# Tensor-engine warm-up on a zeroed operand in two bursts, and a re-timed split of weight units into high and low parts across the first and shared steps

A Trainium2 kernel in raw Bass, reviewed for correctness before it was run.

## The reference

~~~python
import numpy as np
import jax
import jax.numpy as jnp
def _softmax(x, axis=-1):
    return jax.nn.softmax(x, axis=axis)
def _gelu(x):
    return jax.nn.gelu(x, approximate=True)
def _silu(x):
    return jax.nn.silu(x)
def _sigmoid(x):
    return jax.nn.sigmoid(x)
def _layernorm(x, axis=-1, eps=1e-05):
    m = jnp.mean(x, axis=axis, keepdims=True)
    v = jnp.var(x, axis=axis, keepdims=True)
    return (x - m) / jnp.sqrt(v + eps)
def _scatter_add(tgt, idx, src, axis=0):
    return tgt.at[idx].add(src)
def _segment_sum(src, seg, n):
    return jax.ops.segment_sum(src, seg, n)
kernel_name = 'mk_flamingo_gated_d1_seqx_r8_3665f5'
def setup_inputs(seed: int=0):
    np.random.seed(seed)
    _w = jnp.asarray
    def _rec_inputs():
        import jax
        import jax.numpy as jnp
        _rk = jax.random.key(seed)
        x = -0.000125 + 0.9999 * jax.random.normal(jax.random.fold_in(_rk, 1), (4, 256, 256), jnp.float32)
        _lenS = 256 - jax.random.randint(jax.random.fold_in(_rk, 7), (4,), 0, max(1, 256 // 4) + 1, jnp.int32)
        _lenS2 = 256 - jax.random.randint(jax.random.fold_in(_rk, 8), (4,), 0, max(1, 256 // 4) + 1, jnp.int32)
        itok_BxS_13_99985 = jax.random.randint(jax.random.fold_in(_rk, 11), (4, 256), 13, 99986, jnp.int32)
        _ctx_2048P = jax.random.normal(jax.random.fold_in(_rk, 12), (4, 16, 256), jnp.float32)
        _ctx_2048c = jax.random.dirichlet(jax.random.fold_in(_rk, 512), 0.3 * jnp.ones((16,), jnp.float32), (4, 256))
        _ctx_2048t = jnp.einsum('bsk,bkd->bsd', _ctx_2048c, _ctx_2048P)
        _ctx_2048t = _ctx_2048t * jax.lax.rsqrt(jnp.mean(jnp.square(_ctx_2048t)) + 1e-12) * 0.953939
        ctx_2048 = 6.82029e-06 + 0.0200006 * (_ctx_2048t + 0.3 * jax.random.normal(jax.random.fold_in(_rk, 612), (4, 256, 256), jnp.float32))
        _g = jax.random.normal(jax.random.fold_in(_rk, 9001), (2, 1), jnp.float32)
        _g = jnp.sign(_g) * jnp.maximum(jnp.abs(_g), 1.0) + (_g == 0) * 1.0
        g_xattn = _g[0]
        g_ffn = _g[1]
        return (x, itok_BxS_13_99985, ctx_2048, g_xattn, g_ffn)
    x, itok_BxS_13_99985, ctx_2048, g_xattn, g_ffn = _rec_inputs()
    def _L0_xattn_setup():
        import jax, jax.numpy as jnp
        import numpy as np
        B, S, D = (4, 512, 256)
        E = 4
        F = 1024 // E
        VOCAB = 12500
        key = jax.random.key(seed)
        k1, k2, k3, k4, k5 = jax.random.split(key, 5)
        hidden_states = jax.random.normal(k1, (B, S, D), dtype=jnp.float32)
        token_ids = jax.random.randint(k2, (B, S), 0, VOCAB, dtype=jnp.int64)
        Wg = jax.random.normal(k3, (E, F, D), dtype=jnp.float32) * 0.02
        Wu = jax.random.normal(k4, (E, F, D), dtype=jnp.float32) * 0.02
        Wd = jax.random.normal(k5, (E, D, F), dtype=jnp.float32) * 0.02
        return {'hidden_states': hidden_states, 'token_ids': token_ids, 'Wg': Wg, 'Wu': Wu, 'Wd': Wd}
    _L0_xattn_all = _L0_xattn_setup()
    _L0_xattn_in = {k: v for k, v in _L0_xattn_all.items() if k in ()}
    del _L0_xattn_all
    def _L0_ffn_setup():
        import jax, jax.numpy as jnp
        import numpy as np
        B, S, H = (4, 256, 256)
        E, I, IS = (16, 176, 704)
        TOP_K = 4
        NORM_TOPK_PROB = False
        def _routing_weights(x, router_w):
            logits = x @ router_w.T
            probs = jax.nn.softmax(logits.astype(jnp.float32), axis=-1)
            vals, idx = jax.lax.top_k(probs, TOP_K)
            if NORM_TOPK_PROB:
                vals = vals / jnp.sum(vals, axis=-1, keepdims=True)
            T = x.shape[0]
            w_dense = jnp.zeros((T, probs.shape[-1]), probs.dtype)
            w_dense = w_dense.at[jnp.arange(T)[:, None], idx].set(vals)
            return w_dense.astype(x.dtype)
        def _moe_experts(x, gate_w, up_w, down_w, w_dense):
            def body(acc, ew):
                gw, uw, dw, w = ew
                h = jax.nn.silu(x @ gw.T) * (x @ uw.T)
                return (acc + w[:, None] * (h @ dw.T), None)
            acc, _ = jax.lax.scan(body, jnp.zeros_like(x), (gate_w, up_w, down_w, w_dense.T))
            return acc
        key = jax.random.key(seed)
        ks = jax.random.split(key, 9)
        s = 0.02
        return {'hidden_states': jax.random.normal(ks[0], (B, S, H), jnp.float32), 'router_w': jax.random.normal(ks[1], (E, H), jnp.float32) * s, 'gate_w': jax.random.normal(ks[2], (E, I, H), jnp.float32) * s, 'up_w': jax.random.normal(ks[3], (E, I, H), jnp.float32) * s, 'down_w': jax.random.normal(ks[4], (E, H, I), jnp.float32) * s, 'shared_gate_w': jax.random.normal(ks[5], (IS, H), jnp.float32) * s, 'shared_up_w': jax.random.normal(ks[6], (IS, H), jnp.float32) * s, 'shared_down_w': jax.random.normal(ks[7], (H, IS), jnp.float32) * s, 'se_gate_w': jax.random.normal(ks[8], (1, H), jnp.float32) * s}
    _L0_ffn_all = _L0_ffn_setup()
    _L0_ffn_in = {k: v for k, v in _L0_ffn_all.items() if k in ('router_w', 'gate_w', 'up_w', 'down_w', 'shared_gate_w', 'shared_up_w', 'shared_down_w', 'se_gate_w')}
    del _L0_ffn_all
    return {'x': x, 'itok_BxS_13_99985': itok_BxS_13_99985, 'ctx_2048': ctx_2048, 'g_xattn': g_xattn, 'g_ffn': g_ffn, 'L0_ffn_router_w': _L0_ffn_in['router_w'], 'L0_ffn_gate_w': _L0_ffn_in['gate_w'], 'L0_ffn_up_w': _L0_ffn_in['up_w'], 'L0_ffn_down_w': _L0_ffn_in['down_w'], 'L0_ffn_shared_gate_w': _L0_ffn_in['shared_gate_w'], 'L0_ffn_shared_up_w': _L0_ffn_in['shared_up_w'], 'L0_ffn_shared_down_w': _L0_ffn_in['shared_down_w'], 'L0_ffn_se_gate_w': _L0_ffn_in['se_gate_w']}
def reference(x, itok_BxS_13_99985, ctx_2048, g_xattn, g_ffn, L0_ffn_router_w, L0_ffn_gate_w, L0_ffn_up_w, L0_ffn_down_w, L0_ffn_shared_gate_w, L0_ffn_shared_up_w, L0_ffn_shared_down_w, L0_ffn_se_gate_w):
    import jax
    import jax.numpy as jnp
    def _L0_xattn_ref(hidden_states, token_ids, Wg, Wu, Wd):
        import jax, jax.numpy as jnp
        import numpy as np
        B, S, D = (4, 512, 256)
        E = 4
        F = 1024 // E
        VOCAB = 12500
        tokens_per_expert = VOCAB // E
        tid = jnp.clip(token_ids, 0, VOCAB - 1)
        expert_ids = jnp.minimum(tid // tokens_per_expert, E - 1)
        out = jnp.zeros_like(hidden_states)
        for e in range(E):
            g = jax.nn.silu(jnp.einsum('bsd,fd->bsf', hidden_states, Wg[e]))
            u = jnp.einsum('bsd,fd->bsf', hidden_states, Wu[e])
            y = jnp.einsum('bsf,df->bsd', g * u, Wd[e])
            out = jnp.where((expert_ids == e)[..., None], y, out)
        return out
    def _L0_ffn_ref(hidden_states, router_w, gate_w, up_w, down_w, shared_gate_w, shared_up_w, shared_down_w, se_gate_w):
        import jax, jax.numpy as jnp
        import numpy as np
        B, S, H = (4, 256, 256)
        E, I, IS = (16, 176, 704)
        TOP_K = 4
        NORM_TOPK_PROB = False
        def _routing_weights(x, router_w):
            logits = x @ router_w.T
            probs = jax.nn.softmax(logits.astype(jnp.float32), axis=-1)
            vals, idx = jax.lax.top_k(probs, TOP_K)
            if NORM_TOPK_PROB:
                vals = vals / jnp.sum(vals, axis=-1, keepdims=True)
            T = x.shape[0]
            w_dense = jnp.zeros((T, probs.shape[-1]), probs.dtype)
            w_dense = w_dense.at[jnp.arange(T)[:, None], idx].set(vals)
            return w_dense.astype(x.dtype)
        def _moe_experts(x, gate_w, up_w, down_w, w_dense):
            def body(acc, ew):
                gw, uw, dw, w = ew
                h = jax.nn.silu(x @ gw.T) * (x @ uw.T)
                return (acc + w[:, None] * (h @ dw.T), None)
            acc, _ = jax.lax.scan(body, jnp.zeros_like(x), (gate_w, up_w, down_w, w_dense.T))
            return acc
        b, s, h = hidden_states.shape
        x = hidden_states.reshape(-1, h)
        w_dense = _routing_weights(x, router_w)
        moe_out = _moe_experts(x, gate_w, up_w, down_w, w_dense)
        shared = jax.nn.silu(x @ shared_gate_w.T) * (x @ shared_up_w.T) @ shared_down_w.T
        shared = jax.nn.sigmoid(x @ se_gate_w.T) * shared
        return (moe_out + shared).reshape(b, s, h)
    x = x + jnp.tanh(g_xattn[0]) * _L0_xattn_ref(_layernorm(x, axis=-1), itok_BxS_13_99985, ctx_2048, ctx_2048, ctx_2048)
    x = x + jnp.tanh(g_ffn[0]) * _L0_ffn_ref(_layernorm(x, axis=-1), L0_ffn_router_w, L0_ffn_gate_w, L0_ffn_up_w, L0_ffn_down_w, L0_ffn_shared_gate_w, L0_ffn_shared_up_w, L0_ffn_shared_down_w, L0_ffn_se_gate_w)
    return x
_drawn_inputs = setup_inputs
def setup_inputs(seed=0):
    import zlib
    import numpy as np
    out = dict(_drawn_inputs(seed))
    spreads = {}
    factors = {'L0_ffn_router_w': 8.0,
     'L0_ffn_gate_w': 8.0,
     'L0_ffn_up_w': 8.0,
     'L0_ffn_down_w': 8.0,
     'L0_ffn_shared_gate_w': 4.228,
     'L0_ffn_shared_up_w': 4.207,
     'L0_ffn_shared_down_w': 4.196,
     'L0_ffn_se_gate_w': 8.0}
    for name, (base, spread) in spreads.items():
        noise = np.random.default_rng([zlib.crc32(name.encode()), seed]).standard_normal(out[name].shape)
        drawn = base * np.exp(spread * noise) if base else spread * noise
        out[name] = jnp.asarray(drawn.astype(out[name].dtype))
    for name, factor in factors.items():
        out[name] = (out[name] * factor).astype(out[name].dtype)
    return out
~~~

## The kernel before

This version passed the check below.

Parts that the change does not touch are left out, as marked.

~~~python
from contextlib import ExitStack
import concourse.bass as bass
from concourse import mybir
P = 128
D = 256
KD = D // P
NT = 8
TOK = NT * P
E1, E2, TOPK = 4, 16, 4
I2 = 176
IB = I2 - P
LO = 64
CH = 4
CA = CH - 1
T1 = NT + E1 - 1
T2 = (TOPK * TOK + E2 * (P - 1)) // P
J1, J2 = T1 + 1, T2 + 1
BEFORE = NT // 2
N2 = T1 + CA * NT + BEFORE
N3 = N2 + T2
N = N3 + NT - BEFORE
GB = T1 + NT
YB = T1 + NT + BEFORE
LATE = E2 - TOPK + 1
G = 4
EARLY = G + NT
RING = 8
S1 = 6
WARM = 20
VOCAB = 12500
EPS = 1e-5
NZ = E2 + 2
GU, DA, DB1, DB2 = 0, 4 * 2 * I2, 4 * 2 * I2 + 2 * D, 4 * 2 * I2 + 3 * D
SLOT = 4 * 2 * I2 + 4 * D
RAW = 2 * 2 * I2 + 2 * D
SB = 2
SHARED_SLOT = [12, 13, 14, 16]
ALU = mybir.AluOpType
ACT = mybir.ActivationFunctionType
AX = mybir.AxisListType
F32 = mybir.dt.float32
F32R = mybir.dt.float32r
I32 = mybir.dt.int32
C_TRI, C_ONE, C_IOTA, C_ROW1, C_ROW2 = 0, P, 2 * P, 3 * P, 3 * P + NT
C_BEFORE = C_ROW2 + TOPK * NT
C_THR = C_BEFORE + E2 * E2
C_START = C_THR + S1
C_END = C_START + J2
R_RANK, R_TOT, R_INV = 160, 288, 432
def f32(ap):
    return ap.bitcast(F32)
def moe_kernel(nc, x, tok, gates, ctx_w, units, router, const_a, const_b, out):
    xn_d = nc.dram_tensor("xn_d", (TOK, D), F32).ap()
    y_d = nc.dram_tensor("y_d", ((TOPK * NT + T2) * P, D), F32).ap()
    with ExitStack() as ctx:
# ... lines 56 to 58 left out
        ctx.enter_context(nc.sbuf_tensor("arena", [P, total // 4], F32))
# ... lines 60 to 68 left out
        W = sb("W", [P, E2 + 1, SLOT], F32R)
        stage = sb("stage", [P, SB, RAW])
        xT = sb("xT", [P, NT, 2, KD * P], F32R)
        xs = sb("xs", [P, NT, D])
        xg = sb("xg", [P, G, D])
# ... lines 74 to 107 left out
        cb = tmp("cb", [P, C_END])
        cr = tmp("cr", [P, 2, P], F32R)
        oh = tmp("oh", [P, TOPK, NT * E2])
        best = tmp("best", [P, NT, 8])
# ... lines 112 to 136 left out
        def bank(name):
            return ctx.enter_context(nc.psum_tensor(name, [P, 512], F32))
        psR = bank("psR")
        psX = bank("psX")
        psG = [bank(f"psG{i}") for i in range(2)]
        psH = [bank(f"psH{i}") for i in range(2)]
        psYb = [bank(f"psY{i}") for i in range(2)]
        def psY(y):
            return psYb[y % 2][:, 0:D]
        def sem(name):
            return ctx.enter_context(nc.semaphore(name))
        s_tok, s_cb, s_gate, s_ca, s_rw = (sem(n) for n in ("tok_in", "const_b_in", "gates_in", "const_a_in", "router_in"))
        s_stage = [sem(f"stage_in{i}") for i in range(SB)]
        s_x = [sem(f"token_tile_in{i}") for i in range(NT)]
        s_cr = sem("routing_consts_rounded")
        s_rwhi, s_rwlo = sem("router_hi"), sem("router_lo")
        s_whi, s_wlo, s_wlo_pool = sem("unit_hi"), sem("unit_lo"), sem("unit_lo_by_pool")
        s_tanh = sem("tanh_done")
        s_v = sem("vector_chain")
        s_sel, s_rank = sem("selection_ready"), sem("ranks_done")
        s_ab, s_inv = sem("one_hots_ready"), sem("inverse_step_done")
        s_idx, s_pairs = sem("token_order_ready"), sem("first_moe_steps_ready")
        s_half, s_var, s_rstd = sem("exponent_set"), sem("variance_ready"), sem("rstd_ready")
        s_shift, s_shift2 = sem("shift_ready"), sem("second_shift_ready")
        s_xs = [sem(f"residual_started{i}") for i in range(NT)]
        s_xn1, s_xn = sem("first_normed"), sem("second_normed")
        s_xnd = sem("normed_stored")
        s_zero = sem("packed_gap_zeroed")
        s_started, s_count = sem("experts_started"), sem("started_experts_counted")
        s_idx2, s_et = sem("sorted_rows_known"), sem("tile_experts_ready")
        s_early = [sem(f"early_rows_in{i}") for i in range(EARLY)]
        s_gath = [sem(f"sorted_rows_in{i}") for i in range(RING)]
        s_scat = [sem(f"y_scattered{i}") for i in range(4)]
        s_fin = [sem(f"results_in{i}") for i in range(NT)]
        s_out = sem("out_stored")
        s_xt, s_xhi, s_xlo = sem("x_transposed"), sem("xT_hi"), sem("xT_lo")
        s_mm1, s_act, s_hid = sem("inner_done"), sem("silu_done"), sem("hidden_ready")
        s_ht, s_hthi, s_htlo = sem("hidden_transposed"), sem("hT_hi"), sem("hT_lo")
        s_mm2 = sem("outer_done")
        s_yacc = sem("outer_added")
        s_ysb = sem("y_copied")
        s_lgt, s_sub, s_exp = sem("logits_done"), sem("logits_shifted"), sem("exp_done")
        s_diag, s_sum = sem("diagonals_ready"), sem("results_summed")
        s_comb = sem("combined")
        block = ctx.enter_context(nc.Block())
        NU = 2 + CH + E2
        def second(n):
            return N2 <= n < N3
        def shared_step(n):
            s = n - T1 if n < N2 else n - T1 - T2
            return (s % CA, s // CA) if s < CA * NT else (CA, s - CA * NT)
        def y_group(n):
            if n < T1:
                return n
            if second(n):
                return YB + n - N2
            c, t = shared_step(n)
            return T1 + t if c < CA else T1 + NT + t + (T2 if n >= N3 else 0)
        def y_edges(n):
            if n < T1 or second(n):
                return True, True
            c, _ = shared_step(n)
            return c in (0, CA), c >= CA - 1
        def x_group(n):
            if n < T1:
                return n
            return GB + n - N2 if second(n) else T1 + shared_step(n)[1]
        def x_slot(g):
            if g < T1:
                return NT - 3 + g % 3
            return g - T1 if g < GB else (g - GB) % 2
        def x_at(n):
            if n == 0:
                return [1, 2]
            if n < GB - 2:
                return [n + 2]
            return [GB + n + 2 - N2] if second(n + 2) else []
        def last_use(g):
            before = [n for n in range(N3) if x_group(n) < g and x_slot(x_group(n)) == x_slot(g)]
            return max(before) if before else None
        def wait_y_read(eng, y):
            if YB <= y < YB + T2:
                eng.wait_ge(s_ysb, y - YB + 1)
            else:
                eng.wait_ge(s_yacc, y + 1 - (T2 if y > YB else 0))
        def rows_of(j):
            if j < EARLY:
                return xn[:, j - G, :] if j >= G else xg[:, j, :]
            i = (j - EARLY) % RING
            return xg[:, i, :] if i < G else f32(xT[:, 2 + (i - G) // 2, (i - G) % 2, :])
        def rows_sem(j):
            return (s_early[j], 16) if j < EARLY else (s_gath[(j - EARLY) % RING], 16 * ((j - EARLY) // RING + 1))
        RANKS_AT, INVERSE_AT = 10, 15
        SPLIT_AT = {-1: [0, 1, 2], 1: [3], 4: [4], 7: [5], 10: [6], T1: [7], T1 + 2: [8], T1 + 4: [9], T1 + 6: [10],
                    T1 + 8: [11], T1 + 11: [12], T1 + 14: [13], T1 + 17: [14], T1 + 20: [15], T1 + 23: [16],
                    T1 + 24: [17], T1 + 26: [18]}
        POOL_LO = [0, 2, 3, 4, 5, 6, 7, 8, 9, 10, 11, 12, 13, 14, 15]
        HI_AT = {N2 + 6 * i + m + (1 if i < 2 else 2): (2 + CH + LATE + i, m) for i in range(TOPK - 1) for m in range(3)}
        LO_AT = {n + 3: part for n, part in HI_AT.items()}
        def wait_unit(eng, u):
            if u in POOL_LO:
                eng.wait_ge(s_wlo_pool, POOL_LO.index(u) + 1)
            else:
                eng.wait_ge(s_wlo, u - sum(p < u for p in POOL_LO) + 1)
        def unit_slot(u):
            return SHARED_SLOT[u - 2] if u < 2 + CH else u - 2 - CH
        BY_PE = range(1, NT, 2)
        def mid(ap, n, m):
            return ap.rearrange("p (o m) -> p o m", o=1).to_broadcast([P, n, m])
        def last(ap, n, m):
            return ap.rearrange("p (n o) -> p n o", o=1).to_broadcast([P, n, m])
        def lo_parts(u):
            st = stage[:, u % SB, :]
            if u < 2:
                w = cw[:, 2 * u:2 * u + 2, :, :]
                return [(w[:, :, 1, :], w[:, :, 0, :], st[:, 0:2 * KD * D].rearrange("p (e n) -> p e n", e=2))]
            w, g = W[:, unit_slot(u), :], KD * 2 * I2
            return [(w[:, g:2 * g], w[:, 0:g], st[:, 0:g]),
                    (w[:, DA + D:DA + 2 * D], w[:, DA:DA + D], st[:, g:g + D]),
                    (w[0:IB, DB2:DB2 + D], w[0:IB, DB1:DB1 + D], st[0:IB, g + D:RAW])]
        def wait_slot_free(eng, u):
            slot = unit_slot(u)
            if u < 2 + CH:
                return
            if slot in (8, 9):
# ... lines 262 to 269 left out
        def _(sp):
            def load_unit(u):
                if u >= SB:
                    wait_unit(sp, u - SB)
                if u < 2:
                    sp.dma_start(stage[:, u, 0:2 * KD * D], ctx_w[u]).then_inc(s_stage[u % SB], 16)
                else:
                    sp.dma_start(stage[:, u % SB, :], units[u - 2]).then_inc(s_stage[u % SB], 16)
            sp.dma_start(tsb[:, :], tok).then_inc(s_tok, 16)
# ... lines 279 to 291 left out
        def _(pool):
# ... lines 293 to 302 left out
            def gather_sorted(j):
                if j >= EARLY + RING:
                    pool.wait_ge(s_xt, GB + j - RING + 1)
                elif j >= EARLY + G:
                    pool.wait_ge(s_mm1, N2)
                elif j >= EARLY:
                    pool.wait_ge(s_xt, GB + j - EARLY + 1)
                pool.indirect_dma_start(rows_of(j), None, xn_d, bass.IndirectOffsetOnAxis(ap=gidx2[:, j:j + 1], axis=0)).then_inc(rows_sem(j)[0], 16)
            def scatter(j):
                pool.wait_ge(s_ysb, j + 1)
                pool.indirect_dma_start(y_d, bass.IndirectOffsetOnAxis(ap=didx[:, j:j + 1], axis=0), ysb[:, j % 4, :], None).then_inc(s_scat[j % 4], 16)
            pool.memset(half[:, :], -0.5).then_inc(s_half, 1)
            pool.wait_ge(s_half, 1)
            split_lo(0)
            pool.wait_ge(s_idx, 1)
            for t in range(NT // 2):
                gather_tokens(t)
            rsqrt(0, 0)
            rsqrt(0, 1)
            gather_tokens(4)
            gather_tokens(5)
            rsqrt(0, 2)
            gather_tokens(6)
            gather_tokens(7)
            rsqrt(0, 3)
            split_lo(2)
            rsqrt(0, 4)
            rsqrt(0, 5)
            split_lo(3)
            rsqrt(0, 6)
            rsqrt(0, 7)
            for n in range(T1 + INVERSE_AT + 2 * TOPK):
                if 0 <= n - E1 - 1 < NT:
                    rsqrt(1, n - E1 - 1)
                for u in SPLIT_AT.get(n, []):
                    if u in POOL_LO and n > 1:
                        split_lo(u)
            pool.wait_ge(s_idx2, 1)
            pool.wait_ge(s_xnd, 16 * NT)
            pool.wait_ge(s_xt, GB)
            for j in range(EARLY):
                gather_sorted(j)
            for j in range(T2 + 4):
                if j < G:
                    gather_sorted(EARLY + j)
                    gather_sorted(EARLY + G + j)
                if EARLY + RING <= j + RING < T2:
                    gather_sorted(j + RING)
                if j >= 4:
                    scatter(j - 4)
            for t in range(NT):
                pool.wait_ge(s_comb, t + 1)
                pool.indirect_dma_start(out, bass.IndirectOffsetOnAxis(ap=gidx[:, t:t + 1], axis=0), xs[:, t, :], None).then_inc(s_out, 16)
            pool.wait_ge(s_out, 16 * NT)
        @block.scalar
        def _(a):
            def split_hi(u, parts=(0, 1, 2)):
                st, g = stage[:, u % SB, :], KD * 2 * I2
                if parts[0] == 0:
                    a.wait_ge(s_stage[u % SB], 16 * (u // SB + 1))
                    wait_slot_free(a, u)
                if u < 2:
# ... lines 365 to 373 left out
            def x_hi(g):
                a.wait_ge(s_xt, g + 1)
                if last_use(g) is not None:
                    a.wait_ge(s_mm1, last_use(g) + 1)
                a.activation(xT[:, x_slot(g), 0, :], psX[:, 0:D], ACT.Copy).then_inc(s_xhi, 1)
            def silu(n):
                width = D if n < T1 else I2
                a.wait_ge(s_mm1, n + 1)
                if n >= 2:
                    a.wait_ge(s_hid, n - 1)
                a.activation(act[:, n % 2, 0:width], psG[n % 2][:, 0:width], ACT.Silu).then_inc(s_act, 1)
            def hT_hi(n):
                a.wait_ge(s_ht, n + 1)
# ... lines 387 to 389 left out
                if n < T1:
                    hi = hT[:, u, 0:4, :].rearrange("p (k h) n -> p k h n", h=2)[:, :, 0, :]
                    a.activation(hi, psH[u][:, 0:D].rearrange("p (k n) -> p k n", k=KD), ACT.Copy).then_inc(s_hthi, 1)
                else:
                    a.activation(hT[:, u, 0, :], psH[u][:, 0:P], ACT.Copy)
                    a.activation(hT[0:IB, u, 4, :], psH[u][0:IB, P:2 * P], ACT.Copy).then_inc(s_hthi, 1)
# ... lines 396 to 404 left out
            def y_out(j):
                a.wait_ge(s_mm2, N2 + j + 1)
                if j >= 4:
                    a.wait_ge(s_scat[j % 4], 16 * (j // 4))
                a.activation(ysb[:, j % 4, :], psY(YB + j), ACT.Copy).then_inc(s_ysb, 1)
            a.wait_ge(s_cb, 16)
            a.activation(act[:, 0, 0:1], cb[:, 0:1], ACT.Silu)
            a.activation(cr[:, :, :].rearrange("p a n -> p (a n)"), cb[:, 0:2 * P], ACT.Copy).then_inc(s_cr, 1)
            a.wait_ge(s_gate, 16)
            a.activation(tg[:, :], gsb[:, :], ACT.Tanh).then_inc(s_tanh, 1)
            a.wait_ge(s_rw, 16)
            a.activation(rw[:, 0, :], rraw[:, :, :].rearrange("p k n -> p (k n)"), ACT.Copy).then_inc(s_rwhi, 1)
            split_hi(0)
            split_hi(1)
            split_hi(2)
            first_norm(0)
            x_hi(0)
            first_norm(1)
            first_norm(2)
            for n in range(N + 2):
                if n < N:
                    silu(n)
                if 1 <= n <= N:
                    hT_hi(n - 1)
                for g in x_at(n):
                    x_hi(g)
                if n < T1 - 3:
                    first_norm(n + 3)
                if n < NT:
                    a.wait_ge(s_x[n], 16)
                    a.dma_start(xs[:, n, :], xn[:, n, :]).then_inc(s_xs[n], 16)
                if 0 <= n - E1 - 4 < NT:
                    t = n - E1 - 4
                    a.wait_ge(s_shift2, t + 1)
                    a.activation(xn[:, t, :], xs[:, t, :], ACT.Identity, bias=shift[:, 1, t:t + 1], scale=rstd[:, 1, t:t + 1]).then_inc(s_xn, 1)
                    a.wait_ge(s_xn, t + 1)
                    a.dma_start(xn_d[t * P:(t + 1) * P, :], xn[:, t, :]).then_inc(s_xnd, 16)
                if n == T1 + NT - 1:
                    a.wait_ge(s_sub, 1)
                    a.activation(pr[:, :, :], lg[:, :, :], ACT.Exp).then_inc(s_exp, 1)
                if second(n - 2):
                    y_out(n - 2 - N2)
                for u in SPLIT_AT.get(n, []):
                    split_hi(u)
                if n in HI_AT:
                    u, m = HI_AT[n]
                    split_hi(u, (m,))
            a.wait_ge(s_mm2, N3)
            for q, t in enumerate(BY_PE):
                if q >= 2:
                    a.wait_ge(s_sum, q - 1)
                for k in range(TOPK):
                    ins = a.activation(diag[:, q % 2, k, :], ident, ACT.Copy, scale=wk[:, k, t:t + 1])
                ins.then_inc(s_diag, 1)
        @block.tensor
        def _(pe):
            W1 = {}
            def x_transpose(g):
                if g < T1:
                    pe.wait_ge(s_xn1, g + 1)
                    src = xg[:, g % G, :]
                elif g < GB:
                    pe.wait_ge(s_xn, g - T1 + 1)
                    src = xn[:, g - T1, :]
                else:
                    j = g - GB
                    pe.wait_ge(*rows_sem(j))
                    src = rows_of(j)
                if g >= 1:
                    pe.wait_ge(s_xlo, g)
                pe.transpose(psX[:, 0:P], src[:, 0:P], ident)
                pe.transpose(psX[:, P:D], src[:, P:D], ident).then_inc(s_xt, 1)
            def weights(n, rows, first, count):
                if n < T1:
                    return cw[0:rows, bass.ds(W1[n], 1), :, :].rearrange("p o h n -> p (o h n)")[:, first:first + count]
                if not second(n):
                    return W[0:rows, SHARED_SLOT[shared_step(n)[0]], first:first + count]
                return W[0:rows, bass.ds(W1[n], 1), first:first + count].rearrange("p o n -> p (o n)")
            def load_expert(n):
                if n < T1:
                    W1[n] = pe.value_load(tile1[0:1, 0, n:n + 1], min_val=0, max_val=E1 - 1)
                elif second(n):
                    j = n - N2
                    W1[n] = pe.value_load(etile[0:1, j:j + 1], min_val=0, max_val=E2 - 1)
            def inner(n):
                if n >= T1 and not second(n):
                    c, t = shared_step(n)
                    if t == 0:
                        wait_unit(pe, 2 + c)
                if second(n):
                    j = n - N2
                    if j == 0:
                        for u in (POOL_LO[-1], 2 + CH + LATE - 1):
                            wait_unit(pe, u)
                    if j % NT == 0 and 1 <= j // NT < TOPK:
                        wait_unit(pe, 2 + CH + LATE + j // NT - 1)
                if n < N2 or n == N3 - 1:
                    pe.wait_ge(s_xlo, x_group(n) + 1)
                hi, lo, width = (0, KD * D, D) if n < T1 else (0, KD * 2 * I2, 2 * I2)
                o, slot = psG[n % 2][:, 0:width], x_slot(x_group(n))
                for k in range(KD):
                    b = slice(k * P, (k + 1) * P)
                    whi = weights(n, P, hi + k * width, width)
                    pe.matmul(o, xT[:, slot, 0, b], whi, start=(k == 0), stop=False)
                    pe.matmul(o, xT[:, slot, 1, b], whi, start=False, stop=False)
                    mm = pe.matmul(o, xT[:, slot, 0, b], weights(n, P, lo + k * width, width), start=False, stop=(k == KD - 1))
                mm.then_inc(s_mm1, 1)
            def transpose(n):
                u, width = n % 2, D if n < T1 else I2
                pe.wait_ge(s_hid, n + 1)
                pe.transpose(psH[u][:, 0:P], hid[:, u, 0:P], ident)
                pe.transpose(psH[u][0:width - P, P:2 * P], hid[:, u, P:width], ident).then_inc(s_ht, 1)
            def outer(n):
                pe.wait_ge(s_htlo, n + 1)
                (start, stop), y, u = y_edges(n), y_group(n), n % 2
                if start and y >= 2:
                    wait_y_read(pe, y - 2)
                o = psY(y)
# ... lines 523 to 530 left out
                R = LO + IB
# ... lines 532 to 536 left out
                pe.matmul(o, hT[0:IB, u, 4, :], weights(n, IB, DB2, D), start=False, stop=stop).then_inc(s_mm2, 1)
            tri, one = cr[:, 0, :], cr[:, 1, :]
            def ranks(e, totals, w):
                n = NT * e
                pe.matmul(psR[:, R_RANK:R_RANK + n], tri, sel[:, 0:n], start=True, stop=False, skip_group_check=True)
                for t in range(NT - 1):
                    m = NT - 1 - t
                    pe.matmul(psR[:, R_RANK + (t + 1) * e:R_RANK + n].rearrange("p (m e) -> p m e", e=e), one,
                              sel[:, t * e:(t + 1) * e].rearrange("p (o e) -> p o e", o=1).to_broadcast([P, m, e]),
                              start=False, stop=(t == NT - 2), skip_group_check=True)
                pe.matmul(psR[:, R_TOT:R_TOT + w], one, totals, start=True, stop=True).then_inc(s_rank, 1)
            def inverse(i, cols, first, last):
                pe.wait_ge(s_ab, i + 1)
                for c in range(NT // 2):
                    mm = pe.matmul(psR[:, R_INV:R_INV + cols], bm[:, i % 2, c, :], am[:, i % 2, c, 0:cols],
                                   start=(first and c == 0), stop=(last and c == NT // 2 - 1))
                mm.then_inc(s_inv, 1)
            def logits(t):
                if t == 0:
                    pe.wait_ge(s_rwlo, 1)
                pe.wait_ge(s_xlo, T1 + t + 1)
                for k in range(KD):
                    b, z = slice(k * P, (k + 1) * P), slice(k * NZ, (k + 1) * NZ)
                    o = psR[:, t * NZ:(t + 1) * NZ]
                    pe.matmul(o, xT[:, t, 0, b], rw[:, 0, z], start=(k == 0), stop=False)
                    pe.matmul(o, xT[:, t, 0, b], rw[:, 1, z], start=False, stop=False)
                    mm = pe.matmul(o, xT[:, t, 1, b], rw[:, 0, z], start=False, stop=(k == KD - 1))
                mm.then_inc(s_lgt, 1)
            pe.wait_ge(s_cr, 1)
            pe.wait_ge(s_sel, 1)
            ranks(E1, lt[:, :, :].rearrange("p t e -> p (t e)"), NT * S1)
            inverse(0, NT, True, False)
            inverse(1, NT, False, True)
            for i in range(WARM):
                pe.matmul(psG[0][:, 0:D], one, cr[:, :, :].rearrange("p a n -> p (a n)"), start=True, stop=True)
            pe.wait_ge(s_ca, 16)
            x_transpose(0)
            wait_unit(pe, 1)
            pe.wait_ge(s_pairs, 1)
            load_expert(0)
            for n in range(N + 2):
                if n < N:
                    inner(n)
                if n == N2 - 2:
                    pe.wait_ge(s_et, 1)
                if n + 1 < N:
                    load_expert(n + 1)
                if 1 <= n <= N:
                    transpose(n - 1)
                if T1 <= n < T1 + NT:
                    logits(n - T1)
                for g in x_at(n):
                    x_transpose(g)
                if n == T1 + RANKS_AT:
                    pe.wait_ge(s_sel, 2)
                    ranks(E2, sel[:, :], NT * E2)
                if n == T1 + RANKS_AT + 2:
                    pe.wait_ge(s_started, 1)
                    pe.matmul(psR[:, R_TOT:R_TOT + J2], one[0:E2, :], started[:, :], start=True, stop=True).then_inc(s_count, 1)
                if 0 <= n - T1 - INVERSE_AT < 2 * TOPK:
                    i = n - T1 - INVERSE_AT
# ... lines 598 to 600 left out
            for q, t in enumerate(BY_PE):
                pe.wait_ge(s_diag, q + 1)
                pe.wait_ge(s_fin[t], 16)
                if q >= 2:
                    pe.wait_ge(s_comb, t - 3)
                else:
                    pe.wait_ge(s_hid, N)
                for k in range(TOPK):
                    mm = pe.matmul(psG[q % 2][:, 0:D], diag[:, q % 2, k, :], fin[:, t, k, :], start=(k == 0), stop=(k == TOPK - 1))
                mm.then_inc(s_sum, 1)
        @block.vector
        def _(v):
# ... lines 613 to 619 left out
            def stats_of(h, t):
                v.bn_stats(stats[:, t, :], (xs if h else xn)[:, t, :]).then_inc(s_v, 1)
                done[0] += 1
                seen[h, t] = done[0]
# ... lines 624 to 631 left out
            def shift_of(h, t):
                v.wait_ge(s_rstd, h * NT + t + 1)
                v.scalar_tensor_tensor(shift[:, h, t:t + 1], mv[:, h, t, 0:1], -1.0, rstd[:, h, t:t + 1], ALU.mult, ALU.mult).then_inc(s_shift2 if h else s_shift, 1)
            def split_lo(u):
                v.wait_ge(s_whi, u + 1)
# ... lines 637 to 645 left out
            def x_lo(g):
                v.wait_ge(s_xhi, g + 1)
                slot = x_slot(g)
                v.tensor_tensor(xT[:, slot, 1, :], psX[:, 0:D], f32(xT[:, slot, 0, :]), ALU.subtract).then_inc(s_xlo, 1)
            def hidden(n):
                u, up, width = (n % 2, 0, D) if n < T1 else (n % 2, I2, I2)
                v.wait_ge(s_act, n + 1)
                if n >= 2:
                    v.wait_ge(s_ht, n - 1)
                v.tensor_tensor(hid[:, u, 0:width], act[:, u, 0:width], psG[u][:, up:up + width], ALU.mult).then_inc(s_hid, 1)
            def hT_lo(n):
                u = n % 2
                v.wait_ge(s_hthi, n + 1)
                if n < T1:
                    both = hT[:, u, 0:4, :].rearrange("p (k h) n -> p k h n", h=2)
                    v.tensor_tensor(both[:, :, 1, :], psH[u][:, 0:D].rearrange("p (k n) -> p k n", k=KD), f32(both[:, :, 0, :]), ALU.subtract).then_inc(s_htlo, 1)
                else:
                    v.tensor_tensor(hT[:, u, 1, :], psH[u][:, 0:P], f32(hT[:, u, 0, :]), ALU.subtract)
                    v.tensor_tensor(hT[LO:LO + IB, u, 4, :], psH[u][0:IB, P:2 * P], f32(hT[0:IB, u, 4, :]), ALU.subtract).then_inc(s_htlo, 1)
# ... lines 665 to 668 left out
                    v.wait_ge(s_xs[n], 16)
                if n >= 1:
                    v.wait_ge(s_yacc, n)
                to = xs[:, bass.ds(t, 1), :].rearrange("p o n -> p (o n)")
                v.scalar_tensor_tensor(to, psY(n), mask[:, n:n + 1], to, ALU.mult, ALU.add).then_inc(s_yacc, 1)
            def add_shared(n):
                c, t = shared_step(n)
                if c >= CA - 1:
                    v.wait_ge(s_mm2, n + 1)
                    v.wait_ge(s_yacc, T1 + t + 1 if c == CA else T1)
                    v.scalar_tensor_tensor(xs[:, t, :], psY(y_group(n)), wse[:, t:t + 1], xs[:, t, :], ALU.mult, ALU.add).then_inc(s_yacc, 1)
            iota = cb[:, C_IOTA:C_IOTA + P]
            by = lambda ap, e: ap.rearrange("p (t e) -> p t e", e=e)
            t3 = lambda ap: by(ap, E2)
            def one_hots(i, c0, cols, rows):
                c, n = slice(c0, c0 + NT // 2), NT // 2
                if i >= 2:
                    v.wait_ge(s_inv, i - 1)
                a = am[:, i % 2, :, 0:cols]
                step(v.tensor_tensor(a, mid(cb[:, C_START:C_START + cols], n, cols), last(start[:, c], n, cols), ALU.is_equal))
                v.tensor_tensor(a, f32(a), last(cb[:, rows + c0:rows + c0 + n], n, cols), ALU.mult)
                v.tensor_tensor(bm[:, i % 2, :, :], mid(iota, n, P), last(posj[:, c], n, P), ALU.is_equal).then_inc(s_ab, 1)
            def places(k):
                c = slice(0, k * NT)
                step(v.tensor_scalar(posj[:, c], posi[:, c], P - 1, None, ALU.bitwise_and))
                step(v.tensor_tensor(start[:, c], posi[:, c], posj[:, c], ALU.subtract))
            v.memset(f32(hT[32:LO, :, 4, :]), 0.0).then_inc(s_zero, 1)
            v.wait_ge(s_tok, 16)
            v.wait_ge(s_cb, 16)
            step(v.tensor_tensor(lt[:, :, :], last(tsb[:, :], NT, S1), mid(cb[:, C_THR:C_THR + S1], NT, S1), ALU.is_lt))
            w1 = NT * E1
            v.tensor_tensor(by(sel[:, 0:w1], E1), f32(lt[:, :, 1:E1 + 1]), f32(lt[:, :, 0:E1]), ALU.subtract).then_inc(s_sel, 1)
            v.wait_ge(s_rank, 1)
            step(v.tensor_reduce(starts[:, :], psR[:, R_TOT:R_TOT + NT * S1].rearrange("p (t e) -> p e t", e=S1), AX.X, ALU.add))
            step(v.tensor_tensor(by(key[:, 0:w1], E1), by(psR[:, R_RANK:R_RANK + w1], E1), mid(starts[:, 0:E1], NT, E1), ALU.add))
            step(v.tensor_tensor(eq[:, 0:w1], key[:, 0:w1], f32(sel[:, 0:w1]), ALU.mult))
            step(v.tensor_reduce(posi[:, 0:NT], by(eq[:, 0:w1], E1), AX.X, ALU.max))
            places(1)
            one_hots(0, 0, NT, C_ROW1)
            one_hots(1, NT // 2, NT, C_ROW1)
            S, m = starts[:, 1:E1], E1 - 1
            c8 = key[:, 0:m * NT].rearrange("p (e k) -> p e k", k=NT)
            step(v.tensor_tensor(c8, mid(cb[:, C_START:C_START + NT], m, NT), last(S, m, NT), ALU.is_le))
            step(v.tensor_reduce(mx[:, 0:m], c8, AX.X, ALU.add))
            v.wait_ge(s_inv, 2)
            v.tensor_copy(gidx[:, :], psR[:, R_INV:R_INV + NT]).then_inc(s_idx, 1)
            step(v.tensor_tensor(mx[:, 0:m], mx[:, 0:m], iota[:, 0:m], ALU.add))
            step(v.tensor_tensor(sm3[:, :, :], mid(mx[:, 0:m], J1, m), last(iota[:, 0:J1], J1, m), ALU.is_le))
            step(v.tensor_reduce(sm[:, 0, :], sm3[:, :, :], AX.X, ALU.add))
            step(v.tensor_tensor(sm[:, 1, :], iota[:, 0:J1], sm[:, 0, :], ALU.subtract))
            v.wait_ge(s_ca, 16)
            step(v.tensor_copy(tile1[:, :, :], sm[:, 0:2, :]),
                 [v.tensor_scalar(sm[:, 2, :], sm[:, 1, :], float(P), lane, ALU.mult, ALU.add)])
# ... lines 722 to 742 left out
            v.wait_ge(s_pairs, 1)
            v.wait_ge(s_zero, 1)
            z = psR[:, 0:NT * NZ].rearrange("p (t z) -> p t z", z=NZ)[:, :, 0:E2]
            zse = psR[:, 0:NT * NZ].rearrange("p (t z) -> p t z", z=NZ)[:, :, E2]
# ... lines 747 to 781 left out
            def positions(ks):
                for k in ks:
                    e = eq2 if k % 2 else eq
                    step(v.tensor_tensor(e[:, :], oh[:, k, :], key[:, :], ALU.mult))
                    step(v.tensor_reduce(posi[:, k * NT:(k + 1) * NT], t3(e[:, :]), AX.X, ALU.max))
# ... lines 787 to 801 left out
            for n in range(N + 2):
# ... lines 803 to 819 left out
                if 2 <= n < T1 + 2:
                    add_first(n - 2)
                elif s >= NT and n - 2 < N and not second(n - 2):
                    add_shared(n - 2)
                if 0 <= late < NT:
# ... lines 825 to 829 left out
                    mean_of(1, late)
                    var_of(1, late)
                if s == NT - 1:
                    best_logits()
                    shared_gate()
                    for m in range(T1, n - 1):
                        add_shared(m)
                if s == NT:
                    selection()
                if s == NT + 1:
                    expert_weights()
                if s == RANKS_AT:
                    expert_tiles()
                    experts_started()
                if s == RANKS_AT + 1:
                    positions([0, 1])
                if s == RANKS_AT + 2:
                    positions([2, 3])
                    places(TOPK)
                if s == RANKS_AT + 3:
                    tile_experts()
                if 0 <= s - INVERSE_AT + 2 < 2 * TOPK:
                    i = s - INVERSE_AT + 2
                    one_hots(2 + i, i * NT // 2, J2, C_ROW2)
                if s == INVERSE_AT + 2 * TOPK - 1:
                    sorted_rows()
                for u in SPLIT_AT.get(n, []):
                    if u not in POOL_LO and n >= 0:
                        split_lo(u)
                if n in LO_AT:
                    split_lo_part(*LO_AT[n])
            v.wait_ge(s_yacc, YB + NT - BEFORE)
            for t in range(NT):
                if t in BY_PE:
                    v.wait_ge(s_sum, BY_PE.index(t) + 1)
                    v.tensor_tensor(xs[:, t, :], psG[BY_PE.index(t) % 2][:, 0:D], xs[:, t, :], ALU.add).then_inc(s_comb, 1)
                    continue
                v.wait_ge(s_fin[t], 16)
                for k in range(TOPK):
                    ins = v.scalar_tensor_tensor(xs[:, t, :], fin[:, t, k, :], wk[:, k, t:t + 1], xs[:, t, :], ALU.mult, ALU.add)
                    if k < TOPK - 1:
                        step(ins)
                ins.then_inc(s_comb, 1)
def kernel(x, itok_BxS_13_99985, ctx_2048, g_xattn, g_ffn, L0_ffn_router_w, L0_ffn_gate_w, L0_ffn_up_w,
           L0_ffn_down_w, L0_ffn_shared_gate_w, L0_ffn_shared_up_w, L0_ffn_shared_down_w, L0_ffn_se_gate_w):
    import numpy as np
    import concourse.bacc as bacc
    from concourse.bass_utils import run_bass_kernel_spmd
    def blocks(w):
        n, _, c = w.shape
        return w.reshape(n, KD, P, c).transpose(0, 2, 1, 3).reshape(n, P, KD * c)
    def chunks(w):
        return w.reshape(CH, I2, D)
    gate = np.concatenate([chunks(L0_ffn_shared_gate_w), L0_ffn_gate_w])
    up = np.concatenate([chunks(L0_ffn_shared_up_w), L0_ffn_up_w])
    down = np.concatenate([L0_ffn_shared_down_w.reshape(D, CH, I2).transpose(1, 2, 0), L0_ffn_down_w.transpose(0, 2, 1)])
    units = np.zeros((CH + E2, P, RAW), np.float32)
    units[:, :, 0:KD * 2 * I2] = blocks(np.concatenate([gate, up], axis=1).transpose(0, 2, 1))
    units[:, :, KD * 2 * I2:KD * 2 * I2 + D] = down[:, 0:P]
# ... lines 889 to 918 left out
    for name, a in arrays.items():
        a = np.ascontiguousarray(a)
        feed[name] = a
        args.append(nc.dram_tensor(name, a.shape, mybir.dt.from_np(a.dtype), kind="ExternalInput").ap())
    args.append(nc.dram_tensor("out", (TOK, D), F32, kind="ExternalOutput").ap())
# ... lines 924 to 927 left out
~~~

## The change

The change keeps the tensor engine busy from the start: 17 dummy matmuls on a zeroed `xT` slot run before the first ranking, and 40 more run after the inverse steps, so that the array clock is up when the real work begins. The weight-split schedule `SPLIT_AT` is spread more evenly. The high parts of shared units 3, 4 and 5 are cut into three pieces, one per step through `HI_AT`, so that no single step of the scalar engine carries a whole one of these units. The vector engine takes its low splits one step after the scalar engine's high splits, so that it does not stall on them.

~~~diff
--- before.py
+++ after.py
@@ -25,9 +25,9 @@
 G = 4
 EARLY = G + NT
 RING = 8
 S1 = 6
-WARM = 20
+WARM, WARM2 = 17, 40
 VOCAB = 12500
 EPS = 1e-5
 NZ = E2 + 2
 GU, DA, DB1, DB2 = 0, 4 * 2 * I2, 4 * 2 * I2 + 2 * D, 4 * 2 * I2 + 3 * D
@@ -160,9 +160,9 @@
         s_shift, s_shift2 = sem("shift_ready"), sem("second_shift_ready")
         s_xs = [sem(f"residual_started{i}") for i in range(NT)]
         s_xn1, s_xn = sem("first_normed"), sem("second_normed")
         s_xnd = sem("normed_stored")
-        s_zero = sem("packed_gap_zeroed")
+        s_zero, s_warm = sem("packed_gap_zeroed"), sem("warm_up_zeros")
         s_started, s_count = sem("experts_started"), sem("started_experts_counted")
         s_idx2, s_et = sem("sorted_rows_known"), sem("tile_experts_ready")
         s_early = [sem(f"early_rows_in{i}") for i in range(EARLY)]
         s_gath = [sem(f"sorted_rows_in{i}") for i in range(RING)]
@@ -226,14 +226,16 @@
             return xg[:, i, :] if i < G else f32(xT[:, 2 + (i - G) // 2, (i - G) % 2, :])
         def rows_sem(j):
             return (s_early[j], 16) if j < EARLY else (s_gath[(j - EARLY) % RING], 16 * ((j - EARLY) // RING + 1))
         RANKS_AT, INVERSE_AT = 10, 15
-        SPLIT_AT = {-1: [0, 1, 2], 1: [3], 4: [4], 7: [5], 10: [6], T1: [7], T1 + 2: [8], T1 + 4: [9], T1 + 6: [10],
-                    T1 + 8: [11], T1 + 11: [12], T1 + 14: [13], T1 + 17: [14], T1 + 20: [15], T1 + 23: [16],
-                    T1 + 24: [17], T1 + 26: [18]}
+        SPLIT_AT = {-1: [0, 1, 2], 3: [3], 6: [4], 9: [5], T1: [6], T1 + 2: [7], T1 + 4: [8], T1 + 6: [9], T1 + 8: [10],
+                    T1 + 10: [11], T1 + 12: [12], T1 + 14: [13], T1 + 17: [14], T1 + 20: [15], T1 + 22: [16],
+                    T1 + 24: [17], T1 + 25: [18]}
         POOL_LO = [0, 2, 3, 4, 5, 6, 7, 8, 9, 10, 11, 12, 13, 14, 15]
-        HI_AT = {N2 + 6 * i + m + (1 if i < 2 else 2): (2 + CH + LATE + i, m) for i in range(TOPK - 1) for m in range(3)}
-        LO_AT = {n + 3: part for n, part in HI_AT.items()}
+        HI_AT = {n - 2 + m: (u, m) for n, u in ((3, 3), (6, 4), (9, 5)) for m in range(3)}
+        LATE_AT = {N2 + 6 * i + m + (1 if i < 2 else 2): (2 + CH + LATE + i, m) for i in range(TOPK - 1) for m in range(3)}
+        HI_AT.update(LATE_AT)
+        LO_AT = {n + 3: part for n, part in LATE_AT.items()}
         def wait_unit(eng, u):
             if u in POOL_LO:
                 eng.wait_ge(s_wlo_pool, POOL_LO.index(u) + 1)
             else:
@@ -334,9 +336,9 @@
             for n in range(T1 + INVERSE_AT + 2 * TOPK):
                 if 0 <= n - E1 - 1 < NT:
                     rsqrt(1, n - E1 - 1)
                 for u in SPLIT_AT.get(n, []):
-                    if u in POOL_LO and n > 1:
+                    if u in POOL_LO and n > 3:
                         split_lo(u)
             pool.wait_ge(s_idx2, 1)
             pool.wait_ge(s_xnd, 16 * NT)
             pool.wait_ge(s_xt, GB)
@@ -444,9 +446,10 @@
                     a.activation(pr[:, :, :], lg[:, :, :], ACT.Exp).then_inc(s_exp, 1)
                 if second(n - 2):
                     y_out(n - 2 - N2)
                 for u in SPLIT_AT.get(n, []):
-                    split_hi(u)
+                    if (u, 0) not in HI_AT.values():
+                        split_hi(u)
                 if n in HI_AT:
                     u, m = HI_AT[n]
                     split_hi(u, (m,))
             a.wait_ge(s_mm2, N3)
@@ -561,15 +564,19 @@
                     pe.matmul(o, xT[:, t, 0, b], rw[:, 0, z], start=(k == 0), stop=False)
                     pe.matmul(o, xT[:, t, 0, b], rw[:, 1, z], start=False, stop=False)
                     mm = pe.matmul(o, xT[:, t, 1, b], rw[:, 0, z], start=False, stop=(k == KD - 1))
                 mm.then_inc(s_lgt, 1)
+            def warm_up(count):
+                for i in range(count):
+                    pe.matmul(psG[0][:, 0:D], xT[:, 0, 0, 0:P], xT[:, 0, 0, 0:D], start=True, stop=True)
+            pe.wait_ge(s_warm, 1)
+            warm_up(WARM)
             pe.wait_ge(s_cr, 1)
             pe.wait_ge(s_sel, 1)
             ranks(E1, lt[:, :, :].rearrange("p t e -> p (t e)"), NT * S1)
             inverse(0, NT, True, False)
             inverse(1, NT, False, True)
-            for i in range(WARM):
-                pe.matmul(psG[0][:, 0:D], one, cr[:, :, :].rearrange("p a n -> p (a n)"), start=True, stop=True)
+            warm_up(WARM2)
             pe.wait_ge(s_ca, 16)
             x_transpose(0)
             wait_unit(pe, 1)
             pe.wait_ge(s_pairs, 1)
@@ -691,8 +698,9 @@
             def places(k):
                 c = slice(0, k * NT)
                 step(v.tensor_scalar(posj[:, c], posi[:, c], P - 1, None, ALU.bitwise_and))
                 step(v.tensor_tensor(start[:, c], posi[:, c], posj[:, c], ALU.subtract))
+            v.memset(f32(xT[:, 0, 0, :]), 0.0).then_inc(s_warm, 1)
             v.memset(f32(hT[32:LO, :, 4, :]), 0.0).then_inc(s_zero, 1)
             v.wait_ge(s_tok, 16)
             v.wait_ge(s_cb, 16)
             step(v.tensor_tensor(lt[:, :, :], last(tsb[:, :], NT, S1), mid(cb[:, C_THR:C_THR + S1], NT, S1), ALU.is_lt))
@@ -852,10 +860,10 @@
                     i = s - INVERSE_AT + 2
                     one_hots(2 + i, i * NT // 2, J2, C_ROW2)
                 if s == INVERSE_AT + 2 * TOPK - 1:
                     sorted_rows()
-                for u in SPLIT_AT.get(n, []):
-                    if u not in POOL_LO and n >= 0:
+                for u in SPLIT_AT.get(n - 1, []):
+                    if u not in POOL_LO and n >= 1:
                         split_lo(u)
                 if n in LO_AT:
                     split_lo_part(*LO_AT[n])
             v.wait_ge(s_yacc, YB + NT - BEFORE)
~~~

## The check

The check is the build for the chip, then a run in the instruction-level simulator with its race detector on. The run must end, and the outputs must be finite and agree with the reference within bounds. The ways it can end:

A. it passes
B. a data race: two accesses to the same memory (SBUF, PSUM or DRAM) that nothing orders, a PSUM bank conflict among them
C. a semaphore race: a wait that different increments can meet, or an increment or clear that is not ordered with a wait and can change what the wait sees
D. deadlock or hang: instructions wait on each other for ever, whether the build finds the cycle, the simulator stops, or the run times out
E. NaN or inf turns up in an output or on the way
F. wrong values: finite, but they differ from the reference by more than the check allows
G. a read of memory that was never written or still holds another tile's data, or an access out of bounds
H. the build refuses the kernel: no space, an operand or instruction that the hardware rules do not allow, or a check of the builder such as low-precision accumulation
I. the chip stops the program with an error

## The review, before the run

**Warm-up operand.** `v.memset(f32(xT[:, 0, 0, :]), 0.0).then_inc(s_warm, 1)` is the only early writer, and `pe.wait_ge(s_warm, 1)` stands before both bursts. Slot 0 is next written by `x_hi(11)`, because `x_slot(g)` gives 5, 6, 7 for g < T1 = 11. That write waits `s_xt >= 12`, which PE raises after the warm-up in its own order. The Trainium skill's page "TensorE: Matmul & The Clock Gate" says matmuls start and complete in program order, so the reuse is ordered. Shapes are 128x128 by 128x256 into half a bank. `psG[0]` is then overwritten by `inner(0)` with `start=True`. Safe, provided the unshown arena layout puts no early temporary on that slot.

**Order of high splits.** With T1 = 11 and N2 = 39, unit 3 falls on steps 1–3, unit 4 on 4–6, unit 5 on 7–9, unit 6 on 11, up to unit 18 on 36, then 19–21 from 40. The order is monotone, so `s_whi >= u + 1` keeps its meaning if a unit counts once, on its last part. The lag in `LO_AT` (part 0 three steps after its high part) fits that reading. No key of `HI_AT` collides.

**Vector low splits.** `SPLIT_AT.get(n - 1, [])` with `n >= 1` skips key -1 and puts units 16, 17 and 18 at steps 34, 36 and 37, each after its high split. Safe.

**Unit 18 in slot 12.** Shared chunk 0 is last used at step 32, and the split is now at step 36. Safe.

**Stage ring.** `load_unit(u)` waits for unit u-2. Units 4 to 8 each find their predecessor's low split reachable without a later scalar step. Safe.

**Pool's opening order.** This deserves the least trust. The unchanged sequence is `rsqrt(0, 4)`, `rsqrt(0, 5)`, `split_lo(3)`, `rsqrt(0, 6)`, `rsqrt(0, 7)`. The guard moved from `n > 1` to `n > 3` only keeps unit 3 from being split twice. Its place before `rsqrt(0, 6)` stays.

`split_lo(3)` subtracts the high part, so Pool must wait for `s_whi >= 4`. Formerly the scalar engine gave that at step 1, after `first_norm(4)`. Now the third part of unit 3 is at step 3.

In the scalar loop `first_norm(n + 3)` stands before the `HI_AT` block. At step 3 the scalar engine therefore runs `first_norm(6)` first and `split_hi(3, (2,))` afterwards.

What `first_norm(6)` needs: step g of the first MoE works on a token tile read at run time, equal to g minus the expert number, so it can be as high as g. The static wait has to cover tile 6, that is `s_shift >= 7`. `add_first` waits on `s_xs[n]` by the same rule. The seventh count comes from `shift_of(0, 6)`, which does `v.wait_ge(s_rstd, h * NT + t + 1)`, here 7. That count comes from Pool's `rsqrt(0, 6)`.

The cycle is: scalar `first_norm(6)` waits for vector `shift_of(0, 6)`. That waits for Pool `rsqrt(0, 6)`, which stands behind Pool `split_lo(3)`. That waits for the scalar engine's third part of unit 3, which stands behind `first_norm(6)`. `s_whi` stops at 3 and `s_rstd` at 6.

The older version escaped because unit 3 was finished two steps before tile 6 was wanted. Finishing by step 2 would still have been enough.

The bodies of `first_norm` and Pool's `split_lo` are not shown. The escapes are a `first_norm` that waits for fewer tiles, or a `split_hi` that counts each part. The second would let Pool read unwritten parts.

**Units 4 and 5.** Pool's low splits at loop steps 6 and 9 stand before `rsqrt(1, 2)` and `rsqrt(1, 5)`, wanted by the scalar engine only at steps 10 and 13. Their high parts end at steps 6 and 9. No cycle there.

**Numerics.** The values computed are unchanged.

Chances: A 0.12, B 0.04, C 0.01, D 0.78, E 0.01, F 0.01, G 0.01, H 0.01, I 0.01.

Forecast: D

## The result

The version deadlocked.

~~~text
DeadlockException: Deadlock detected!
simulate(): machine quiescent with 18 timeline(s) still parked — deadlock:
  core 0 I-124: parked on SemWait { wait: SyncWait { sync_type: semaphore, id: 120, ant_name: Some("unit_lo_by_pool"), wait_mode: sem_ge_imm, wait_value: Some(3), wait_reg: None }, receive_overhead_ns: 0 }
  core 0 I-218: parked on SemWait { wait: SyncWait { sync_type: semaphore, id: 118, ant_name: Some("unit_hi"), wait_mode: sem_ge_imm, wait_value: Some(4), wait_reg: None }, receive_overhead_ns: 35 }
  core 0 I-219: parked on DeviceAcquire { device: Engine { engine: Pool, component: WAIT_STAGE }, role: OTHER, parts: DeviceParts { mask: 65535, mode: 0 } }
  core 0 I-220: parked on DeviceAcquire { device: Engine { engine: Pool, component: WAIT_STAGE }, role: OTHER, parts: DeviceParts { mask: 65535, mode: 0 } }
  core 0 I-222: parked on DeviceAcquire { device: Engine { engine: Pool, component: WAIT_STAGE }, role: OTHER, parts: DeviceParts { mask: 65535, mode: 0 } }
  core 0 I-224: parked on DeviceAcquire { device: Engine { engine: Pool, component: WAIT_STAGE }, role: OTHER, parts: DeviceParts { mask: 65535, mode: 0 } }
  core 0 I-226: parked on DeviceAcquire { device: Engine { engine: Pool, component: WAIT_STAGE }, role: OTHER, parts: DeviceParts { mask: 65535, mode: 0 } }
  core 0 I-228: parked on DeviceAcquire { device: Engine { engine: Pool, component: WAIT_STAGE }, role: OTHER, parts: DeviceParts { mask: 65535, mode: 0 } }
  core 0 I-230: parked on DeviceAcquire { device: Engine { engine: Pool, component: WAIT_STAGE }, role: OTHER, parts: DeviceParts { mask: 65535, mode: 0 } }
  core 0 I-231: parked on DeviceAcquire { device: Engine { engine: Pool, component: WAIT_STAGE }, role: OTHER, parts: DeviceParts { mask: 65535, mode: 0 } }
  core 0 I-238: parked on DeviceAcquire { device: Engine { engine: Pool, component: ISSUE_QUEUE }, role: OTHER, parts: DeviceParts { mask: 65535, mode: 0 } }
  core 0 I-2405: parked on SemWait { wait: SyncWait { sync_type: semaphore, id: 142, ant_name: Some("first_normed"), wait_mode: sem_ge_imm, wait_value: Some(7), wait_reg: None }, receive_overhead_ns: 12 }
  core 0 I-7240: parked on SemWait { wait: SyncWait { sync_type: semaphore, id: 131, ant_name: Some("rstd_ready"), wait_mode: sem_ge_imm, wait_value: Some(7), wait_reg: None }, receive_overhead_ns: 7 }
  core 0 I-7242: parked on DeviceAcquire { device: Engine { engine: DVE, component: WAIT_STAGE }, role: OTHER, parts: DeviceParts { mask: 65535, mode: 0 } }
  core 0 I-898: parked on SemWait
~~~

## The repair

A later version passed the same check. Against the failing version:

~~~diff
--- before.py
+++ after.py
@@ -324,21 +324,21 @@
             gather_tokens(4)
             gather_tokens(5)
             rsqrt(0, 2)
             gather_tokens(6)
             gather_tokens(7)
             rsqrt(0, 3)
             split_lo(2)
             rsqrt(0, 4)
             rsqrt(0, 5)
-            split_lo(3)
             rsqrt(0, 6)
             rsqrt(0, 7)
+            split_lo(3)
             for n in range(T1 + INVERSE_AT + 2 * TOPK):
                 if 0 <= n - E1 - 1 < NT:
                     rsqrt(1, n - E1 - 1)
                 for u in SPLIT_AT.get(n, []):
                     if u in POOL_LO and n > 3:
                         split_lo(u)
             pool.wait_ge(s_idx2, 1)
             pool.wait_ge(s_xnd, 16 * NT)
             pool.wait_ge(s_xt, GB)
~~~

## Why

The faulty schedule finishes the high part of unit 3 too late for a Pool order that did not move.

**Code order**

- **Pool:** `split_lo(3)` stands before `rsqrt(0, 6)`.
- **Scalar, step 3:** `silu(3)`, `hT_hi(2)`, `x_hi(5)`, then `first_norm(n + 3)` = `first_norm(6)`. The `if n in HI_AT` block comes last. `HI_AT = {n - 2 + m: (u, m) for n, u in ((3, 3), ...` puts the three parts of unit 3 on steps 1, 2 and 3, so the third part follows `first_norm(6)`.
- **Vector:** `shift_of(0, 6)` waits `v.wait_ge(s_rstd, h * NT + t + 1)`, which is 7.

**The ring of waits**

1. Pool's `split_lo(3)` waits for `unit_hi` >= 4 (I-218). That count comes from the scalar engine's third part of unit 3, which stands behind `first_norm(6)`.
2. `first_norm(6)`, by the inference under "Not settled", cannot finish without the shift of tile 6, from vector `shift_of(0, 6)`.
3. `shift_of(0, 6)` waits for `rstd_ready` >= 7 (I-7240). That count comes from Pool's `rsqrt(0, 6)`, which stands behind `split_lo(3)`.

**How the other lines fit**

- I-2405 waits for `first_normed` >= 7. The only such wait in the code shown is `x_transpose(6)`, which PE reaches at step 4 because `x_at(4)` is `[6]`.
- Before it in code order, PE passed `transpose(3)`, which needs `s_hid` >= 4 and therefore `silu(3)`. So the scalar engine had entered step 3 and had already passed parts 0 and 1 of unit 3.
- `unit_hi` was still short of 4, so those two parts do not count. The count comes with the last part.
- I-124, `unit_lo_by_pool` >= 3, is `wait_unit` for unit 3 (index 2 of `POOL_LO`, plus 1). That is the SP queue in `load_unit(5)`, a victim of the ring.
- The Pool and DVE `DeviceAcquire` lines fit instructions queued behind the blocked ones.

In the version before, `1: [3]` split unit 3 whole at scalar step 1, after `first_norm(4)`. Its shift needs only `rsqrt(0, 4)`, which stands ahead of `split_lo(3)`, so there was no ring.

**The repair.** It is one move: `split_lo(3)` now follows `rsqrt(0, 7)`. Pool delivers the seventh `rstd_ready`, the vector engine delivers the shift, `first_norm(6)` runs, the third part of unit 3 counts, and `split_lo(3)` then passes its wait for `unit_hi` >= 4. This breaks an edge of the ring rather than silencing the check. Pool's order of low splits is still 0, 2, 3, 4, so `POOL_LO.index(u) + 1` keeps its meaning.

Passing `rsqrt(0, 6)` is the essential part. `first_norm(7)` belongs to scalar step 4, behind the third part, so, if `first_norm(6)` waits for no more than seven shifts, the step past `rsqrt(0, 7)` is not needed to break this ring (a move past `rsqrt(0, 6)` alone: not run).

The warm-up lines, `s_warm`, the vector's `SPLIT_AT.get(n - 1, [])` and the pieces of units 4 and 5 stay unchanged in the repaired version, which passed. They have no part in the fault. The change of Pool's guard to `n > 3` only prevents a second split of unit 3.

**Not settled.** The body of `first_norm` is left out, and the message is cut off at I-898, so the scalar engine's own wait is not printed. It is inferred: `silu(3)` is done, `first_normed` is below 7, and the repair removes the hang by letting `rsqrt(0, 6)` and `rsqrt(0, 7)` go first.

## On a chip

The same hang is to be expected on a chip, ending in a timeout (not run). The ring lies in each engine's program order and in semaphore values that never arrive, not in timing. The Trainium skill's page "Debugging Trainium Hangs" names an unsatisfiable set of semaphore waits as a usual cause of kernel hangs, and "TensorE: Matmul & The Clock Gate" calls the scalar, vector and GpSimd queues strict FIFO.

## The review in hindsight

The review was right in letter and in cause. The deciding step was to set two program orders side by side: "Its place before `rsqrt(0, 6)` stays" on Pool, and on the scalar engine "`first_norm(n + 3)` stands before the `HI_AT` block". It then followed tile 6 through `shift_of` back to Pool.

Its numbers hold. "`s_whi` stops at 3 and `s_rstd` at 6" agrees with the parked waits for 4 and 7.

It kept two escapes open. The run closes the one about counting each part: the scalar engine was past parts 0 and 1, and `unit_hi` was still below 4. The other, that `first_norm` might wait for fewer tiles, is made unlikely by `first_normed` staying below 7 after `silu(3)`, and by the repair, which works by letting `rsqrt(0, 6)` and `rsqrt(0, 7)` go first.

Its clearance of units 4 and 5 also holds, since the repaired version keeps that schedule and passes.

## What to carry to other kernels

When work is cut into pieces spread over later trips, find the trip in which the last piece raises the semaphore, and what stands before it in that trip. Then find every engine that waits for that count and list what stands behind the wait in its own order. If anything there feeds the work ahead of the last piece, the engines form a ring. A hand-written opening sequence on another engine needs checking as much as the schedule table that was edited.
